# A change to a kernel

A Trainium2 kernel in raw Bass. Each change is traced through the code before it is run; then its result is given, and at the end why.

## The inputs

From the reference program:

~~~python
kernel_name = 'mk_adaln_ffn_d2_seqx_r4_42fb34'
~~~

The reference program's inputs, by name, type and shape:

~~~text
x: float32 [4, 512, 512]
fside_BxSxS_0: float32 [4, 512, 512]
cond_512: float32 [4, 128]
L0_cond_w: float32 [512]
L0_cond_u: float32 [512]
L0_ffn_W: float32 [512, 512]
L0_ffn_gate_w: float32 [8, 512]
L0_ffn_A: float32 [8, 16, 512]
L0_ffn_B: float32 [8, 512, 16]
L1_cond_w: float32 [512]
L1_cond_u: float32 [512]
L1_ffn_router_w: float32 [512, 8]
L1_ffn_Wa: float32 [8, 512, 128]
L1_ffn_Wb: float32 [8, 128, 512]
~~~

## The kernel

This version passes the check below. Parts that the changes do not touch are left out, as marked.

~~~python
from contextlib import ExitStack
from math import log
import concourse.bass as bass
from concourse import mybir
F32 = mybir.dt.float32
F32R = mybir.dt.float32r
U32 = mybir.dt.uint32
ALU = mybir.AluOpType
ACT = mybir.ActivationFunctionType
AX = mybir.AxisListType
P = 128
B, T, C = 4, 512, 512
CT = C // P
TT = T // P
NE = 8
RANK0 = 16
ALPHA = 16.0
CLAMP = 30.0
DEN_MIN = 1e-8
X_MIN = -43.0
LN_TINY = 2.0 ** -63
NORM_MIN = 1e-12
SS_SCALE = 2.0 ** 20
SMALL = 10
def build(nc, xT, kT, cond, wu_dram, w_ffn0, gate0, lora_a, lora_b, router1, wa1, wb1, out,
          comb_dram):
    with ExitStack() as ctx:
        def sb(name, shape, dt=F32):
            return ctx.enter_context(nc.sbuf_tensor(name, shape, dt))
        def sem(name):
            return ctx.enter_context(nc.semaphore(name))
# ... lines 32 to 34 left out
        cond1 = sb("cond1", [P, CT, T])
        cond1_hi = sb("cond1_hi", [P, CT, T], F32R)
        cond1_lo = sb("cond1_lo", [P, CT, T], F32R)
        wffn = sb("wffn", [P, CT, C])
        wgate = sb("wgate", [P, CT, NE])
        wrouter = sb("wrouter", [P, CT, NE])
# ... lines 41 to 54 left out
        comb = sb("comb", [P, 4, T])
# ... lines 56 to 58 left out
        ident = sb("ident", [P, P])
# ... lines 60 to 79 left out
        cw = sb("cw", [P, TT, NE])
        rn = sb("rn", [P, TT])
        acc = ctx.enter_context(nc.psum_tensor("acc", [P, 4, T], F32))
        hb = ctx.enter_context(nc.psum_tensor("hb", [P, 3, T], F32))
        mis = ctx.enter_context(nc.psum_tensor("mis", [P, T], F32))
        lgp = [mis[:, 0:32].rearrange("p (t e) -> p t e", t=TT), mis[:, 32:64].rearrange("p (t e) -> p t e", t=TT)]
        ssp = mis[:, 64:64 + TT]
        HALF, QUARTER = NE * C // 2, NE * C // 4
        stage = {(w, h): x_sb[:, i * HALF:(i + 1) * HALF] for w, h, i in ((0, 0, 1), (1, 0, 2), (0, 1, 3), (1, 1, 2))}
        QUARTERS = [(0, 0), (0, 1), (1, 0), (1, 1), (0, 2), (0, 3), (1, 2), (1, 3)]
        cond_bc = comb[:, 0, :]
        x_in, c_in, wu_in, wf_in, wg_in = sem("x_in"), sem("c_in"), sem("wu_in"), sem("wf_in"), sem("wg_in")
        raw_in = {(w, h): sem(f"raw_in{w}{h}") for w in range(2) for h in range(2)}
        k_in = [sem(f"k_in{i}") for i in range(CT)]
        comb_in = [sem(f"comb_in{i}") for i in range(4)]
        comb_out, y_out = sem("comb_out"), sem("y_out")
        consts_done, setup_v, setup_a, decay_done = (sem(n) for n in ("consts_done", "setup_v", "setup_a", "decay_done"))
        kc_done, fwd_done, bwd_done, den_done, ratio_done = (sem(n) for n in ("kc_done", "fwd_done", "bwd_done", "den_done", "ratio_done"))
        exp_done, scaled_done, lnd_done, y_done = (sem(n) for n in ("exp_done", "scaled_done", "lnd_done", "y_done"))
        ekv_done, g_done, num_done = sem("ekv_done"), sem("g_done"), sem("num_done")
        xc_done, sig_exp, sig_ln, sig_done = (sem(n) for n in ("xc_done", "sig_exp", "sig_ln", "sig_done"))
        cond_done = [sem("cond0_done"), sem("cond1_done")]
        squared, sq_added = sem("squared"), sem("sq_added")
        logits_done, small, edl_done, cw_done = sem("logits_done"), sem("small"), sem("edl_done"), sem("cw_done")
        lnss_done, ssmax_done, rn_done = sem("lnss_done"), sem("ssmax_done"), sem("rn_done")
        lorah_done, cond0_used, wrep_done, wrep_evac, lorah_used = sem("lorah_done"), sem("cond0_used"), sem("wrep_done"), sem("wrep_evac"), sem("lorah_used")
        ffn0_done, acc_read, ct_done, ct_evac = sem("ffn0_done"), sem("acc_read"), sem("ct_done"), sem("ct_evac")
        h_done, hs_done, hi_done, lo_done, exp_out_done = (sem(n) for n in ("h_done", "hs_done", "hi_done", "lo_done", "exp_out_done"))
        ffn1_done = sem("ffn1_done")
        c1hi_done, c1lo_done = sem("c1hi_done"), sem("c1lo_done")
# ... lines 110 to 112 left out
        GROUPS = [(0, 0), (0, 1), (1, 0), (2, 0), (1, 1), (3, 0), (2, 1), (3, 1)]
        WKV = [(0, 0), (0, 1), (1, 0), (1, 1), (2, 0), (3, 0), (2, 1), (3, 1)]
        APART = [(0, 1), (1, 1)]
        RUNS = [WKV[0:5], WKV[5:7], WKV[7:8]]
        def group(b, l):
            return GROUPS.index((b, l))
        def s_of(b, l, ct):
            return WKV.index((b, l)) * CT + ct
        def sig_of(b, l, ct):
            return group(b, l) * CT + ct
        def acc_count(b, l, o):
            return group(b, l) * CT + o + 1
        def acc_before(b, l, o):
            return acc_count(b, l, o) - CT
        def x_tile(b, ct):
            return x_sb[:, (b * CT + ct) * T:(b * CT + ct + 1) * T]
        def col(t, b, l, ct):
            return t[:, b * 8 + l * 4 + ct:b * 8 + l * 4 + ct + 1]
        TILES = [[(b, l, ct) for b, l in run for ct in range(CT)] for run in RUNS]
        def tile_at(run, n):
            return TILES[run][n] if 0 <= n < len(TILES[run]) else None
        def sig_apart(tile):
            return tile[:2] in APART
        def weights_lo(engine, E, n):
            which, c = QUARTERS[n]
            engine.wait_ge(whi_done, n + 1)
            hi, lo = ((wa_hi, wa_lo), (wb_hi, wb_lo))[which]
            how = ("p e k r -> p (e k r)", "p e o -> p (e o)")[which]
            part = slice(c * QUARTER, (c + 1) * QUARTER)
            raw = stage[which, c // 2][:, c % 2 * QUARTER:(c % 2 + 1) * QUARTER]
            E.tensor_tensor(lo[:].rearrange(how)[:, part], raw,
                            hi[:].rearrange(how)[:, part].bitcast(F32), ALU.subtract).then_inc(wlo_done[n // 4], 1)
        @block.sync
        def _(sp):
            sp.dma_start(cond_bc, cond.partition_broadcast(P)).then_inc(c_in, 16)
            sp.dma_start(wu[:], wu_dram).then_inc(wu_in, 16)
            for ct in range(CT):
                sp.dma_start(k_sb[:, ct, :], kT[0, ct]).then_inc(k_in[ct], 16)
# ... lines 151 to 153 left out
            sp.dma_start(wffn[:], w_ffn0).then_inc(wf_in, 16)
            sp.dma_start(wlora_b[:], lora_b).then_inc(wf_in, 16)
            sp.dma_start(wrouter[:], router1).then_inc(wf_in, 16)
            sp.dma_start(stage[0, 0], wa1[:, 0:HALF]).then_inc(raw_in[0, 0], 16)
            sp.dma_start(stage[1, 0], wb1[:, 0:HALF]).then_inc(raw_in[1, 0], 16)
            sp.dma_start(stage[0, 1], wa1[:, HALF:]).then_inc(raw_in[0, 1], 16)
            def x_load(b):
                sp.wait_ge(x_in, 16 * b)
                sp.dma_start(x_sb[:, b * CT * T:(b + 1) * CT * T], xT[b]).then_inc(x_in, 16)
            def k_load(b, l, *cts):
                for ct in cts:
                    sp.wait_ge(num_done, s_of(b, l, ct) - 3)
                    sp.dma_start(k_sb[:, ct, :], kT[b, ct]).then_inc(k_in[ct], 16)
            def comb_store(f):
                sp.wait_ge(ct_evac, f + 1)
                sp.dma_start(comb_dram, combT).then_inc(comb_out, 16)
                sp.wait_ge(comb_out, f * 16 + 16)
            def comb_load(f, *experts):
                for e in experts:
                    if e >= 4:
                        sp.wait_ge(hs_done, f * 8 + e - 3)
                    elif f > 0:
                        sp.wait_ge(acc_read, acc_count(f - 1, 1, 0))
                    sp.dma_start(comb[:, e % 4, :], comb_dram[e, :].partition_broadcast(P)).then_inc(comb_in[e % 4], 16)
            def store(f):
                for o in range(CT):
                    sp.wait_ge(acc_read, acc_count(f, 1, o))
                    sp.dma_start(out[f, :, o, :], x_tile(f, o)).then_inc(y_out, 16)
            k_load(0, 1, 0, 1, 2, 3)
            sp.wait_ge(wlo_done[0], 2)
            x_load(1)
            k_load(1, 0, 0, 1)
            sp.wait_ge(wlo_done[0], 4)
            sp.dma_start(stage[1, 1], wb1[:, HALF:]).then_inc(raw_in[1, 1], 16)
            k_load(1, 0, 2, 3)
            k_load(1, 1, 0, 1)
            comb_store(0)
            comb_load(0, 0, 1, 2, 3)
            k_load(1, 1, 2, 3)
            comb_load(0, 4, 5)
            sp.wait_ge(wlo_done[1], 4)
            x_load(2)
            x_load(3)
            comb_load(0, 6, 7)
            k_load(2, 0, 0, 1, 2, 3)
            store(0)
# ... lines 200 to 218 left out
        def _(dve):
            V = nc.vector
# ... lines 221 to 247 left out
            def forward(tile):
                b, l, ct = tile
                d = col(dec, b, l, ct).broadcast_to([P, T])
                dve.wait_ge(ekv_done, s_of(b, l, ct) + 1)
                for f in (fd, fn):
                    V.tensor_tensor_scan(f[:, ct, :], d, f[:, ct, :], 0.0, ALU.mult, ALU.add).then_inc(fwd_done, 1)
# ... lines 254 to 264 left out
            def ratio(tile):
                b, l, ct = tile
                s = s_of(b, l, ct)
                dve.wait_ge(y_done, s + 1)
                dve.wait_ge(num_done, s + 1)
                if l == 1 and b > 0:
                    dve.wait_ge(c1lo_done, b * 4 + ct - 3)
                    dve.wait_ge(logits_done, group(b - 1, 1) + 1)
                dst = cond1[:, ct, :] if l else fn[:, ct, :]
                V.scalar_tensor_tensor(dst, fd[:, ct, :], 1.0 / DEN_MIN, fn[:, ct, :], ALU.min, ALU.mult).then_inc(ratio_done, 1)
            def cut_x(tile):
                b, l, ct = tile
                if l == 0:
                    dve.wait_ge(x_in, b * 16 + 16)
                else:
                    dve.wait_ge(acc_read, acc_count(b, 0, ct))
                s = sig_of(b, l, ct)
                if s >= 2:
                    pb, pl = GROUPS[(s - 2) // CT]
                    dve.wait_ge(cond_done[pl], pb * CT + (s - 2) % CT + 1)
                V.tensor_scalar(sig[:, ct % 2, :], x_tile(b, ct), X_MIN, None, ALU.max).then_inc(xc_done, 1)
            def condition1(b, ct):
                dve.wait_ge(sig_done, sig_of(b, 1, ct) + 1)
                dve.wait_ge(ratio_done, s_of(b, 1, ct) + 1)
                V.tensor_tensor(cond1[:, ct, :], cond1[:, ct, :], sig[:, ct % 2, :], ALU.mult).then_inc(cond_done[1], 1)
            def top2(b, l):
                z = group(b, l)
                n0 = z * SMALL
                def sync_to(n):
                    dve.wait_ge(small, n0 + n)
                dve.wait_ge(logits_done, z + 1)
                if l == 0:
                    V.tensor_copy(lg[:], lgp[0]).then_inc(small, 1)
                else:
                    dve.wait_ge(lnss_done, b + 1)
                    V.tensor_scalar(rn[:], rn[:], log(NORM_MIN ** 2 * SS_SCALE), None, ALU.max).then_inc(ssmax_done, 1)
                    dve.wait_ge(rn_done, b + 1)
                    V.tensor_tensor(lg[:], lgp[1], rn[:].unsqueeze(2).broadcast_to([P, TT, NE]), ALU.mult).then_inc(small, 1)
                sync_to(1)
                for t in range(TT):
                    last = V.max(mx[:, t, :], lg[:, t, :])
                last.then_inc(small, 1)
                sync_to(2)
                V.tensor_tensor(dlt[:], mx[:, :, 1], mx[:, :, 0], ALU.subtract).then_inc(small, 1)
                for t in range(TT):
                    last = V.max_index(mi[:, t, :], mx[:, t, :], lg[:, t, :])
                last.then_inc(small, 1)
                sync_to(4)
                V.tensor_copy(idxf[:], mi[:, :, 0:2]).then_inc(small, 1)
                dve.wait_ge(edl_done, z + 1)
                V.tensor_scalar(den2[:], edl[:], 1.0, None, ALU.add).then_inc(small, 1)
                sync_to(5)
                dve.wait_ge(consts_done, 3 + NE)
                V.tensor_tensor(oh[:], iota[:], idxf[:].unsqueeze(3).broadcast_to([P, TT, 2, NE]), ALU.is_equal).then_inc(small, 1)
                sync_to(6)
                V.reciprocal(rec2[:], den2[:]).then_inc(small, 1)
                sync_to(8)
                gain = ALPHA if l == 0 else 1.0
                V.tensor_scalar(wp[:, :, 0], rec2[:], gain, None, ALU.mult)
                V.scalar_tensor_tensor(wp[:, :, 1], edl[:], gain, rec2[:], ALU.mult, ALU.mult).then_inc(small, 1)
                sync_to(9)
                V.tensor_tensor(oh[:], oh[:], wp[:].unsqueeze(3).broadcast_to([P, TT, 2, NE]), ALU.mult).then_inc(small, 1)
                sync_to(10)
                if l == 0:
                    wide = (oh[:, :, j, :].unsqueeze(3).broadcast_to([P, TT, NE, RANK0]) for j in range(2))
                    V.tensor_tensor(lora_h[:].rearrange("p (t e r) -> p t e r", t=TT, e=NE), *wide, ALU.add).then_inc(cw_done, 1)
                else:
                    V.tensor_tensor(cw[:], oh[:, :, 0, :], oh[:, :, 1, :], ALU.add).then_inc(cw_done, 1)
            def weigh_lora(b):
                dve.wait_ge(lorah_done, b * 4 + 4)
                dve.wait_ge(wrep_evac, b + 1)
                V.tensor_tensor(lora_h[:], hb[:, 0, :], lora_h[:], ALU.mult).then_inc(lorah_used, 1)
            def residual0(b):
                for o in range(CT):
                    dve.wait_ge(ffn0_done, b * 4 + (o + 1))
                    V.tensor_tensor(x_tile(b, o), acc[:, o, :], x_tile(b, o), ALU.add).then_inc(acc_read, 1)
            def weigh(f, e):
                n = f * 8 + e
                dve.wait_ge(h_done, n + 1)
                dve.wait_ge(comb_in[e % 4], f * 32 + e // 4 * 16 + 16)
                if e >= 2:
                    dve.wait_ge(lo_done, n - 1)
                elif f > 0:
                    dve.wait_ge(acc_read, acc_count(f - 1, 1, 0))
                V.tensor_tensor(hs[:, e % 2, :], hb[:, (e + 2) % 3, :], comb[:, e % 4, :], ALU.mult).then_inc(hs_done, 1)
            def residual1(f):
                for o in range(CT):
                    dve.wait_ge(ffn1_done, f * 4 + (o + 1))
                    V.tensor_tensor(x_tile(f, o), acc[:, o, :], x_tile(f, o), ALU.add).then_inc(acc_read, 1)
            def tick_ahead(n, run):
                to_cut, to_scan = (tile_at(run, n + i) for i in (1, 0))
                if to_cut:
                    cut(to_cut)
                if to_scan:
                    forward(to_scan)
            def tick_back(n, run):
                to_return, to_divide = (tile_at(run, n + i) for i in (-1, -2))
                if to_return:
                    if not sig_apart(to_return):
                        cut_x(to_return)
                    backward(to_return)
                if to_divide and to_divide != (0, 1, CT - 1):
                    ratio(to_divide)
                    if to_divide[1] == 1 and not sig_apart(to_divide):
                        condition1(to_divide[0], to_divide[2])
            def tick(n, run):
                tick_ahead(n, run)
                tick_back(n, run)
            def ticks(run, first, end):
                for n in range(first, end):
                    tick(n, run)
            def late_condition(b):
                for o in range(CT):
                    dve.wait_ge(ffn0_done, b * 4 + (o + 1))
                    V.tensor_tensor(x_tile(b, o), acc[:, o, :], x_tile(b, o), ALU.add).then_inc(acc_read, 1)
                    if o >= 2:
                        condition1(b, o - 2)
                    cut_x((b, 1, o))
                condition1(b, 2)
                if b == 0:
                    ratio((0, 1, CT - 1))
                condition1(b, 3)
            ticks(0, -1, 8)
            top2(0, 0)
            tick_ahead(8, 0)
            weigh_lora(0)
            tick_back(8, 0)
            late_condition(0)
            ticks(0, 9, 10)
            top2(0, 1)
            ticks(0, 10, 11)
            weights_lo(dve, V, 4)
            weigh(0, 0)
            weigh(0, 1)
            for n in range(11, 17):
                tick_ahead(n, 0)
                weigh(0, n - 9)
                tick_back(n, 0)
                if n - 6 < len(QUARTERS):
# ... lines 404 to 409 left out
            weigh_lora(1)
            ticks(0, 20, 22)
            late_condition(1)
            ticks(1, -1, 1)
            top2(2, 0)
            ticks(1, 1, 2)
            top2(1, 1)
            weigh_lora(2)
            ticks(1, 2, 3)
            residual0(2)
            weigh(1, 0)
            weigh(1, 1)
            for n in range(2, 8):
                tick_ahead(n + 1, 1)
                weigh(1, n)
                tick_back(n + 1, 1)
            tick(9, 1)
            residual1(1)
            ticks(2, -1, 1)
            top2(3, 0)
            top2(2, 1)
            weigh_lora(3)
            residual0(3)
            weigh(2, 0)
            weigh(2, 1)
            for n in range(1, 6):
                tick_ahead(n, 2)
                weigh(2, n + 1)
                tick_back(n, 2)
            weigh(2, 7)
            residual1(2)
            top2(3, 1)
            for e in range(NE):
                weigh(3, e)
            residual1(3)
        @block.scalar
        def _(act):
            A = nc.scalar.activation
            nc.scalar.preload_act_table_set("natural_log_exp_and_others")
            act.wait_ge(wu_in, 16)
            A(wu[:, 0], wu[:, 0], ACT.Exp).then_inc(setup_a, 1)
            act.wait_ge(setup_a, 1)
            A(wu[:, 0], wu[:, 0], ACT.Exp, scale=-1.0).then_inc(setup_a, 1)
            act.wait_ge(setup_v, 1)
            A(tf[:], tf[:], ACT.Exp, scale=-1.0).then_inc(setup_a, 1)
            def exps(tile):
                b, l, ct = tile
                for n, buf in enumerate((fd, eu)):
                    act.wait_ge(kc_done, s_of(b, l, ct) * 2 + (n + 1))
                    A(buf[:, ct, :], buf[:, ct, :], ACT.Exp).then_inc(exp_done, 1)
            def scale(tile):
                b, l, ct = tile
                for n, f in enumerate((fd, fn)):
                    act.wait_ge(fwd_done, s_of(b, l, ct) * 2 + (n + 1))
                    A(f[:, ct, 0:T - 1], f[:, ct, 0:T - 1], ACT.Copy, scale=col(omd2, b, l, ct)).then_inc(scaled_done, 1)
            def log_den(tile):
                b, l, ct = tile
                act.wait_ge(den_done, s_of(b, l, ct) + 1)
                A(fd[:, ct, :], fd[:, ct, :], ACT.Ln, bias=lntiny[:, 0:1]).then_inc(lnd_done, 1)
            def inverse_den(tile):
                b, l, ct = tile
                act.wait_ge(lnd_done, s_of(b, l, ct) + 1)
                A(fd[:, ct, :], fd[:, ct, :], ACT.Exp, scale=-1.0).then_inc(y_done, 1)
            def sigmoid(tile, step):
                b, l, ct = tile
                s, buf = sig_of(b, l, ct), sig[:, ct % 2, :]
                if step == 0:
                    act.wait_ge(xc_done, s + 1)
                    A(buf, buf, ACT.Exp, scale=-1.0).then_inc(sig_exp, 1)
                elif step == 1:
                    act.wait_ge(sig_exp, s + 1)
                    A(buf, buf, ACT.Ln, bias=1.0).then_inc(sig_ln, 1)
                else:
                    act.wait_ge(sig_ln, s + 1)
                    A(buf, buf, ACT.Exp, scale=-1.0, bias=ln_gain[:, b:b + 1]).then_inc(sig_done, 1)
            def tick_ahead(n, run):
                to_cut, to_scan = (tile_at(run, n + i) for i in (1, 0))
                if to_cut:
                    exps(to_cut)
                if to_scan:
                    scale(to_scan)
            def tick_back(n, run):
                to_return = tile_at(run, n - 1)
                if to_return is None:
                    return
                with_sig = not sig_apart(to_return)
                if with_sig:
                    sigmoid(to_return, 0)
                    sigmoid(to_return, 1)
                log_den(to_return)
                if with_sig:
                    sigmoid(to_return, 2)
                inverse_den(to_return)
            def tick(n, run):
                tick_ahead(n, run)
                tick_back(n, run)
            def ticks(run, first, end):
                for n in range(first, end):
                    tick(n, run)
            def edl_step(b, l):
                act.wait_ge(small, group(b, l) * SMALL + 3)
                A(edl[:], dlt[:], ACT.Exp).then_inc(edl_done, 1)
            def split_hi(f, ct):
                if f > 0:
                    act.wait_ge(h_done, f * 8)
                act.wait_ge(cond_done[1], f * 4 + ct + 1)
                A(cond1_hi[:, ct, :], cond1[:, ct, :], ACT.Copy).then_inc(c1hi_done, 1)
            def hi_part(f, e):
                n = f * 8 + e
                act.wait_ge(hs_done, n + 1)
                if e >= 2:
                    act.wait_ge(exp_out_done, f * 7 + e - 1)
                elif f > 0:
                    act.wait_ge(acc_read, acc_count(f - 1, 1, 0))
                A(hs_hi[:, e % 2, :], hs[:, e % 2, :], ACT.Copy).then_inc(hi_done, 1)
            def gates1(b):
                act.wait_ge(logits_done, group(b, 1) + 1)
                A(rn[:], ssp, ACT.Ln, scale=SS_SCALE, bias=lntiny[:, 0:1]).then_inc(lnss_done, 1)
                act.wait_ge(ssmax_done, b + 1)
                A(rn[:], rn[:], ACT.Exp, scale=-0.5, bias=lntiny[:, 1:2]).then_inc(rn_done, 1)
                edl_step(b, 1)
            def evac_combT(f):
                act.wait_ge(ct_done, f + 1)
                A(combT, hb[0:NE, 1, :], ACT.Copy).then_inc(ct_evac, 1)
            def weights_hi(n):
                which, c = QUARTERS[n]
                act.wait_ge(raw_in[which, c // 2], 16)
                hi = (wa_hi[:].rearrange("p e k r -> p (e k r)"), wb_hi[:].rearrange("p e o -> p (e o)"))[which]
                raw = stage[which, c // 2][:, c % 2 * QUARTER:(c % 2 + 1) * QUARTER]
                A(hi[:, c * QUARTER:(c + 1) * QUARTER], raw, ACT.Copy).then_inc(whi_done, 1)
            def square(b, ct):
                act.wait_ge(cond_done[1], b * 4 + ct + 1)
                if ct == 0:
                    if b > 0:
                        act.wait_ge(comb_out, b * 16)
                    A(ss[:], cond1[:, ct, :], ACT.Square).then_inc(squared, 1)
                    return
                if ct > 1:
                    act.wait_ge(sq_added, b * 3 + (ct - 1))
                A(sq[:], cond1[:, ct, :], ACT.Square).then_inc(squared, 1)
            act.wait_ge(setup_v, 7)
            A(ln_gain[:], ln_gain[:], ACT.Ln).then_inc(setup_a, 1)
            act.wait_ge(setup_a, 4)
            act.wait_ge(decay_done, 1)
            def wrep_to_sbuf(b):
                act.wait_ge(wrep_done, b + 1)
                A(lora_h[:], hb[:, 1, :], ACT.Copy).then_inc(wrep_evac, 1)
            def late_sigmoids(b):
                for ct in (0, 2):
                    for step in range(3):
                        sigmoid((b, 1, ct), step)
                        sigmoid((b, 1, ct + 1), step)
            for n in range(-1, 9):
                tick(n, 0)
                if n == 7:
                    edl_step(0, 0)
                    wrep_to_sbuf(0)
                if n % 2 == 1 and n > 0:
                    weights_hi(n // 2)
            late_sigmoids(0)
            for ct in range(CT):
                square(0, ct)
                split_hi(0, ct)
            ticks(0, 9, 10)
            gates1(0)
            ticks(0, 10, 11)
            evac_combT(0)
            weights_hi(4)
            hi_part(0, 0)
            hi_part(0, 1)
            for n in range(11, 17):
                if n - 6 < len(QUARTERS):
                    weights_hi(n - 6)
                tick_ahead(n, 0)
                hi_part(0, n - 9)
                tick_back(n, 0)
            ticks(0, 17, 19)
            edl_step(1, 0)
            ticks(0, 19, 20)
            wrep_to_sbuf(1)
            ticks(0, 20, 22)
            late_sigmoids(1)
            for ct in range(CT):
                square(1, ct)
            tick(-1, 1)
            for ct in range(CT):
                split_hi(1, ct)
            tick(0, 1)
            edl_step(2, 0)
            tick(1, 1)
            gates1(1)
            wrep_to_sbuf(2)
            tick(2, 1)
            evac_combT(1)
            hi_part(1, 0)
            hi_part(1, 1)
            for n in range(2, 8):
                tick_ahead(n + 1, 1)
                hi_part(1, n)
                tick_back(n + 1, 1)
                if n >= 5:
# ... lines 611 to 624 left out
                tick_ahead(n, 2)
                hi_part(2, n + 1)
                tick_back(n, 2)
                if n >= 2:
                    square(3, n - 2)
            hi_part(2, 7)
            for ct in range(CT):
                split_hi(3, ct)
            gates1(3)
            evac_combT(3)
            for e in range(NE):
                hi_part(3, e)
        @block.gpsimd
        def _(pool):
            G = nc.gpsimd
            G.memset(ident[:], 0.0).then_inc(consts_done, 1)
            pool.wait_ge(consts_done, 1)
            G.affine_select(out=ident[:], in_=ident[:], compare_op=ALU.not_equal, fill=1.0, base=0,
                            pattern=[[-1, P]], channel_multiplier=1).then_inc(consts_done, 1)
# ... lines 644 to 646 left out
            def ekv_step(tile):
                b, l, ct = tile
                s = s_of(b, l, ct)
                if s >= CT and WKV[s // CT - 1][1] == 0:
                    pool.wait_ge(cond_done[0], WKV[s // CT - 1][0] * CT + ct + 1)
                pool.wait_ge(exp_done, s * 2 + 1)
                G.tensor_tensor(fn[:, ct, :], fd[:, ct, :], k_sb[:, ct, :], ALU.mult).then_inc(ekv_done, 1)
# ... lines 654 to 656 left out
            def numerator(tile):
                b, l, ct = tile
                s = s_of(b, l, ct)
                pool.wait_ge(g_done, s + 1)
                pool.wait_ge(bwd_done, s * 2 + 2)
                G.tensor_tensor(fn[:, ct, :], fn[:, ct, :], k_sb[:, ct, :], ALU.add).then_inc(num_done, 1)
            def condition0(b, ct):
                pool.wait_ge(sig_done, sig_of(b, 0, ct) + 1)
                pool.wait_ge(ratio_done, s_of(b, 0, ct) + 1)
                if b > 0:
                    pool.wait_ge(cond0_used, b * 4 + ct - 3)
                G.tensor_tensor(cond0[:, ct, :], fn[:, ct, :], sig[:, ct % 2, :], ALU.mult).then_inc(cond_done[0], 1)
            def tick_ahead(n, run):
                to_cut = tile_at(run, n + 1)
                if to_cut:
                    ekv_step(to_cut)
            def tick_back(n, run):
                to_return, to_divide = (tile_at(run, n + i) for i in (-1, -2))
                if to_return:
                    numerator(to_return)
                if to_divide and to_divide[1] == 0:
                    condition0(to_divide[0], to_divide[2])
            def tick(n, run):
                tick_ahead(n, run)
                tick_back(n, run)
            def ticks(run, first, end):
                for n in range(first, end):
                    tick(n, run)
            def split_lo(f, ct):
                pool.wait_ge(c1hi_done, f * 4 + (ct + 1))
                G.tensor_tensor(cond1_lo[:, ct, :], cond1[:, ct, :], cond1_hi[:, ct, :].bitcast(F32), ALU.subtract).then_inc(c1lo_done, 1)
            def lo_part(f, e):
                n = f * 8 + e
                pool.wait_ge(hi_done, n + 1)
                G.tensor_tensor(hs_lo[:, e % 2, :], hs[:, e % 2, :], hs_hi[:, e % 2, :].bitcast(F32), ALU.subtract).then_inc(lo_done, 1)
            def add_square(b, ct):
                pool.wait_ge(squared, b * 4 + ct + 1)
                if ct > 1:
                    pool.wait_ge(sq_added, b * 3 + (ct - 1))
                G.tensor_tensor(ss[:], ss[:], sq[:], ALU.add).then_inc(sq_added, 1)
            for n in range(-1, 9):
                tick(n, 0)
                if n % 2 == 1 and n > 0:
                    weights_lo(pool, nc.gpsimd, n // 2)
            for ct in range(CT):
                if ct > 0:
                    add_square(0, ct)
                split_lo(0, ct)
            ticks(0, 9, 11)
            lo_part(0, 0)
            lo_part(0, 1)
            for n in range(11, 17):
                tick_ahead(n, 0)
                lo_part(0, n - 9)
                tick_back(n, 0)
            ticks(0, 17, 22)
            for ct in range(1, CT):
                add_square(1, ct)
            for n in (-1, 0):
                tick(n, 1)
                split_lo(1, 2 * n + 2)
                split_lo(1, 2 * n + 3)
            ticks(1, 1, 3)
            lo_part(1, 0)
            lo_part(1, 1)
            for n in range(2, 8):
                tick_ahead(n + 1, 1)
                lo_part(1, n)
                tick_back(n + 1, 1)
                if n >= 6:
                    add_square(2, n - 5)
            tick(9, 1)
            add_square(2, 3)
            for n in (-1, 0):
                tick(n, 2)
                split_lo(2, 2 * n + 2)
                split_lo(2, 2 * n + 3)
            lo_part(2, 0)
            lo_part(2, 1)
            for n in range(1, 6):
                tick_ahead(n, 2)
                lo_part(2, n + 1)
                tick_back(n, 2)
                if n >= 3:
                    add_square(3, n - 2)
            lo_part(2, 7)
            for ct in range(CT):
                split_lo(3, ct)
            for e in range(NE):
                lo_part(3, e)
        @block.tensor
        def _(pe):
            MM = nc.tensor.matmul
            pe.wait_ge(wf_in, 16 * 5)
            pe.wait_ge(consts_done, 3 + NE)
            def router1_step(b):
                if b in (1, 2):
                    pe.wait_ge(small, group(b + 1, 0) * SMALL + 1)
                pe.wait_ge(cond_done[1], b * 4 + 4)
                for t in range(TT):
                    for k in range(CT):
                        MM(lgp[1][:, t, :], cond1[:, k, t * P:(t + 1) * P], wrouter[:, k, :], start=k == 0, stop=k == CT - 1)
                pe.wait_ge(sq_added, b * 3 + 3)
                for t in range(TT):
                    mm = MM(ssp[:, t:t + 1], ss[:, t * P:(t + 1) * P], ones[:, 0:1], start=True, stop=True)
                mm.then_inc(logits_done, 1)
            def lora_in(b, k):
                MM(hb[:, 0, :], wlora_a[:, k, :], cond0[:, k, :], start=k == 0, stop=k == CT - 1).then_inc(lorah_done, 1)
            def gate0_logits(b, t, k, start):
                mm = MM(lgp[0][:, t, :], cond0[:, k, t * P:(t + 1) * P], wgate[:, k, :], start=start, stop=k == CT - 1,
                        skip_group_check=True)
                if t == TT - 1 and k == CT - 1:
                    mm.then_inc(logits_done, 1)
            def ffn0_tile(b, k, gates):
                for o in range(CT):
                    gates(o)
                    if k == 0 and b > 0:
                        pe.wait_ge(acc_read, acc_before(b, 0, o))
                    mm = MM(acc[:, o, :], wffn[:, k, o * P:(o + 1) * P], cond0[:, k, :], start=k == 0, stop=False)
                mm.then_inc(cond0_used, 1)
            def ffn0_arriving(b):
                for k in range(CT):
                    pe.wait_ge(cond_done[0], b * 4 + k + 1)
                    lora_in(b, k)
                    ffn0_tile(b, k, lambda t: gate0_logits(b, t, k, k == 0 and t == 0))
            def ffn0_gates_first(b):
                pe.wait_ge(cond_done[0], b * 4 + 4)
                for k in range(CT):
                    lora_in(b, k)
                def gates(t):
                    for k in range(CT):
                        gate0_logits(b, t, k, k == 0)
                ffn0_tile(b, 0, gates)
            def lora_weights(b):
                pe.wait_ge(cw_done, group(b, 0) + 1)
                for t in range(TT):
                    mm = MM(hb[:, 1, t * P:(t + 1) * P], lora_h[:, t * P:(t + 1) * P], ident[:], start=True, stop=True)
                mm.then_inc(wrep_done, 1)
            def lora_out(b):
                pe.wait_ge(lorah_used, b + 1)
                for o in range(CT):
                    MM(acc[:, o, :], wlora_b[:, o * P:(o + 1) * P], lora_h[:], start=False, stop=True).then_inc(ffn0_done, 1)
            def turn_comb(f):
                pe.wait_ge(cw_done, group(f, 1) + 1)
                if f in (1, 2):
                    pe.wait_ge(wrep_evac, f + 2)
                for t in range(TT):
                    mm = MM(hb[0:NE, 1, t * P:(t + 1) * P], cw[:, t, :], ident[:], start=True, stop=True)
                mm.then_inc(ct_done, 1)
            def wait_split(which, c):
                n = QUARTERS.index((which, c))
                pe.wait_ge(wlo_done[n // 4], n % 4 + 1)
            def hidden(f, e):
                if e == 2:
                    pe.wait_ge(ct_evac, f + 1)
                if f == 0:
                    wait_split(0, e // 2)
                n = 0
                for k in range(CT):
                    for w, c in ((wa_hi, cond1_hi), (wa_hi, cond1_lo), (wa_lo, cond1_hi)):
                        mm = MM(hb[:, (e + 2) % 3, :], w[:, e, k, :], c[:, k, :], start=n == 0, stop=n == 3 * CT - 1)
                        n += 1
                mm.then_inc(h_done, 1)
            def expert_out(f, e):
                pe.wait_ge(lo_done, f * 8 + (e + 1))
                if f == 0:
                    wait_split(1, e // 2)
                for o in range(CT):
                    if e == 0:
                        pe.wait_ge(acc_read, acc_before(f, 1, o))
                    for n, (w, h) in enumerate(((wb_hi, hs_hi), (wb_hi, hs_lo), (wb_lo, hs_hi))):
                        mm = MM(acc[:, o, :], w[:, e, o * P:(o + 1) * P], h[:, e % 2, :], start=e == 0 and n == 0,
                                stop=e == NE - 1 and n == 2)
                    if e == NE - 1:
                        mm.then_inc(ffn1_done, 1)
                if e < NE - 1:
                    mm.then_inc(exp_out_done, 1)
            def ffn1_first(f):
                pe.wait_ge(c1lo_done, f * 4 + 4)
                hidden(f, 0)
            def ffn1_rest(f):
                hidden(f, 1)
                for e in range(NE):
                    if e + 2 < NE:
                        hidden(f, e + 2)
                    expert_out(f, e)
            def no_gates(t):
                pass
            ffn0_arriving(0)
            lora_weights(0)
            lora_out(0)
            router1_step(0)
            ffn1_first(0)
            turn_comb(0)
            ffn1_rest(0)
            ffn0_gates_first(1)
            for k in (1, 2):
                ffn0_tile(1, k, no_gates)
            lora_weights(1)
            ffn0_tile(1, 3, no_gates)
            lora_out(1)
            for b in (2, 3):
                ffn0_gates_first(b)
                ffn0_tile(b, 1, no_gates)
                router1_step(b - 1)
                ffn0_tile(b, 2, no_gates)
                lora_weights(b)
                ffn0_tile(b, 3, no_gates)
                turn_comb(b - 1)
                lora_out(b)
                ffn1_first(b - 1)
                ffn1_rest(b - 1)
            router1_step(3)
            ffn1_first(3)
            turn_comb(3)
            ffn1_rest(3)
_SHAPES = {
    "xT": (B, P, CT, T), "kT": (B, CT, P, T), "cond": (1, B * P), "wu": (P, 2, 2, CT), "w_ffn0": (P, CT, C),
    "gate0": (P, CT, NE), "lora_a": (P, CT, P), "lora_b": (P, C), "router1": (P, CT, NE),
    "wa1": (P, NE * CT * P), "wb1": (P, NE * C),
}
def kernel(x, fside_BxSxS_0, cond_512, L0_cond_w, L0_cond_u, L0_ffn_W, L0_ffn_gate_w, L0_ffn_A, L0_ffn_B,
# ... lines 879 to 882 left out
    def rows(w):
        return np.asarray(w).reshape(CT, P, -1).transpose(1, 0, 2)
# ... lines 885 to 901 left out
    for name, shape in _SHAPES.items():
        arrays[name + "_dram"] = np.ascontiguousarray(data[name])
        args.append(nc.dram_tensor(name + "_dram", shape, F32, kind="ExternalInput").ap())
    out = nc.dram_tensor("out_dram", (B, P, CT, T), F32, kind="ExternalOutput").ap()
    scratch = nc.dram_tensor("comb_dram", (NE, T), F32).ap()
# ... lines 907 to 911 left out
~~~

## The check

Each version is built for the chip and then run in the instruction-level simulator with its race detector on. The run must end, and the outputs must be finite and agree with the reference within bounds. A version can fail by a data race, a semaphore race, a deadlock, NaN or inf, wrong values, a read of memory that it has not written, or a refusal by the build. The simulator fills memory that was never written with NaN and refuses most reads of bytes that still belong to an earlier tile.

## Change 1, to the kernel above

~~~diff
--- before.py
+++ after.py
@@ -92,6 +92,7 @@
         raw_in = {(w, h): sem(f"raw_in{w}{h}") for w in range(2) for h in range(2)}
         k_in = [sem(f"k_in{i}") for i in range(CT)]
         comb_in = [sem(f"comb_in{i}") for i in range(4)]
+        comb_spread, comb_copied = sem("comb_spread"), sem("comb_copied")
         comb_out, y_out = sem("comb_out"), sem("y_out")
         consts_done, setup_v, setup_a, decay_done = (sem(n) for n in ("consts_done", "setup_v", "setup_a", "decay_done"))
         kc_done, fwd_done, bwd_done, den_done, ratio_done = (sem(n) for n in ("kc_done", "fwd_done", "bwd_done", "den_done", "ratio_done"))
@@ -128,6 +129,10 @@
             return x_sb[:, (b * CT + ct) * T:(b * CT + ct + 1) * T]
         def col(t, b, l, ct):
             return t[:, b * 8 + l * 4 + ct:b * 8 + l * 4 + ct + 1]
+        SPREAD = 2
+        COMB_LOADS = [(f, e) for f in range(B) for e in range(NE) if f > 0 or e >= SPREAD]
+        def comb_count(f, e):
+            return 16 * sum(n % 4 == e % 4 for _, n in COMB_LOADS[:COMB_LOADS.index((f, e)) + 1])
         TILES = [[(b, l, ct) for b, l in run for ct in range(CT)] for run in RUNS]
         def tile_at(run, n):
             return TILES[run][n] if 0 <= n < len(TILES[run]) else None
@@ -170,10 +175,8 @@
                 sp.wait_ge(comb_out, f * 16 + 16)
             def comb_load(f, *experts):
                 for e in experts:
-                    if e >= 4:
+                    if f > 0 or e >= 4:
                         sp.wait_ge(hs_done, f * 8 + e - 3)
-                    elif f > 0:
-                        sp.wait_ge(acc_read, acc_count(f - 1, 1, 0))
                     sp.dma_start(comb[:, e % 4, :], comb_dram[e, :].partition_broadcast(P)).then_inc(comb_in[e % 4], 16)
             def store(f):
                 for o in range(CT):
@@ -188,7 +191,7 @@
             k_load(1, 0, 2, 3)
             k_load(1, 1, 0, 1)
             comb_store(0)
-            comb_load(0, 0, 1, 2, 3)
+            comb_load(0, 2, 3)
             k_load(1, 1, 2, 3)
             comb_load(0, 4, 5)
             sp.wait_ge(wlo_done[1], 4)
@@ -338,10 +341,16 @@
                 for o in range(CT):
                     dve.wait_ge(ffn0_done, b * 4 + (o + 1))
                     V.tensor_tensor(x_tile(b, o), acc[:, o, :], x_tile(b, o), ALU.add).then_inc(acc_read, 1)
+            def split_lo(f, ct):
+                dve.wait_ge(c1hi_done, f * 4 + (ct + 1))
+                V.tensor_tensor(cond1_lo[:, ct, :], cond1[:, ct, :], cond1_hi[:, ct, :].bitcast(F32), ALU.subtract).then_inc(c1lo_done, 1)
             def weigh(f, e):
                 n = f * 8 + e
                 dve.wait_ge(h_done, n + 1)
-                dve.wait_ge(comb_in[e % 4], f * 32 + e // 4 * 16 + 16)
+                if (f, e) in COMB_LOADS:
+                    dve.wait_ge(comb_in[e % 4], comb_count(f, e))
+                else:
+                    dve.wait_ge(comb_copied, e + 1)
                 if e >= 2:
                     dve.wait_ge(lo_done, n - 1)
                 elif f > 0:
@@ -374,27 +383,40 @@
                 for n in range(first, end):
                     tick(n, run)
             def late_condition(b):
-                for o in range(CT):
+                def end_ffn0(o):
                     dve.wait_ge(ffn0_done, b * 4 + (o + 1))
                     V.tensor_tensor(x_tile(b, o), acc[:, o, :], x_tile(b, o), ALU.add).then_inc(acc_read, 1)
-                    if o >= 2:
-                        condition1(b, o - 2)
-                    cut_x((b, 1, o))
-                condition1(b, 2)
+                end_ffn0(0)
+                cut_x((b, 1, 0))
+                end_ffn0(1)
+                cut_x((b, 1, 1))
+                end_ffn0(2)
+                end_ffn0(3)
+                condition1(b, 0)
+                cut_x((b, 1, 2))
+                condition1(b, 1)
+                cut_x((b, 1, 3))
                 if b == 0:
                     ratio((0, 1, CT - 1))
+                split_lo(b, 0)
+                split_lo(b, 1)
+                condition1(b, 2)
                 condition1(b, 3)
-            ticks(0, -1, 8)
+                split_lo(b, 2)
+                split_lo(b, 3)
+            ticks(0, -1, 7)
             top2(0, 0)
-            tick_ahead(8, 0)
+            ticks(0, 7, 8)
             weigh_lora(0)
-            tick_back(8, 0)
+            ticks(0, 8, 9)
             late_condition(0)
-            ticks(0, 9, 10)
+            tick_ahead(9, 0)
             top2(0, 1)
-            ticks(0, 10, 11)
+            tick_back(9, 0)
+            tick_ahead(10, 0)
+            weigh(0, 0)
+            tick_back(10, 0)
             weights_lo(dve, V, 4)
-            weigh(0, 0)
             weigh(0, 1)
             for n in range(11, 17):
                 tick_ahead(n, 0)
@@ -413,8 +435,8 @@
             ticks(1, -1, 1)
             top2(2, 0)
             ticks(1, 1, 2)
+            weigh_lora(2)
             top2(1, 1)
-            weigh_lora(2)
             ticks(1, 2, 3)
             residual0(2)
             weigh(1, 0)
@@ -425,7 +447,10 @@
                 tick_back(n + 1, 1)
             tick(9, 1)
             residual1(1)
-            ticks(2, -1, 1)
+            tick(-1, 2)
+            for ct in range(CT):
+                split_lo(2, ct)
+            tick(0, 2)
             top2(3, 0)
             top2(2, 1)
             weigh_lora(3)
@@ -437,8 +462,10 @@
                 weigh(2, n + 1)
                 tick_back(n, 2)
             weigh(2, 7)
+            top2(3, 1)
+            for ct in range(CT):
+                split_lo(3, ct)
             residual1(2)
-            top2(3, 1)
             for e in range(NE):
                 weigh(3, e)
             residual1(3)
@@ -528,6 +555,10 @@
                 act.wait_ge(ssmax_done, b + 1)
                 A(rn[:], rn[:], ACT.Exp, scale=-0.5, bias=lntiny[:, 1:2]).then_inc(rn_done, 1)
                 edl_step(b, 1)
+            def copy_spread_comb():
+                for e in range(SPREAD):
+                    act.wait_ge(comb_spread, e + 1)
+                    A(comb[:, e, :], acc[:, 2 + e, :], ACT.Copy).then_inc(comb_copied, 1)
             def evac_combT(f):
                 act.wait_ge(ct_done, f + 1)
                 A(combT, hb[0:NE, 1, :], ACT.Copy).then_inc(ct_evac, 1)
@@ -559,23 +590,32 @@
                     for step in range(3):
                         sigmoid((b, 1, ct), step)
                         sigmoid((b, 1, ct + 1), step)
+                    if ct == 0:
+                        square(b, 0)
+                        split_hi(b, 0)
+                split_hi(b, 1)
+                square(b, 1)
+                for ct in (2, 3):
+                    square(b, ct)
+                    split_hi(b, ct)
             for n in range(-1, 9):
                 tick(n, 0)
+                if n == 6:
+                    edl_step(0, 0)
                 if n == 7:
-                    edl_step(0, 0)
                     wrep_to_sbuf(0)
-                if n % 2 == 1 and n > 0:
-                    weights_hi(n // 2)
+                if n % 2 == 0 and n > 0:
+                    weights_hi(n // 2 - 1)
             late_sigmoids(0)
-            for ct in range(CT):
-                square(0, ct)
-                split_hi(0, ct)
-            ticks(0, 9, 10)
+            tick_ahead(9, 0)
             gates1(0)
-            ticks(0, 10, 11)
+            tick_back(9, 0)
+            copy_spread_comb()
             evac_combT(0)
+            tick_ahead(10, 0)
+            hi_part(0, 0)
+            tick_back(10, 0)
             weights_hi(4)
-            hi_part(0, 0)
             hi_part(0, 1)
             for n in range(11, 17):
                 if n - 6 < len(QUARTERS):
@@ -589,18 +629,14 @@
             wrep_to_sbuf(1)
             ticks(0, 20, 22)
             late_sigmoids(1)
-            for ct in range(CT):
-                square(1, ct)
-            tick(-1, 1)
-            for ct in range(CT):
-                split_hi(1, ct)
-            tick(0, 1)
+            ticks(1, -1, 1)
             edl_step(2, 0)
             tick(1, 1)
+            wrep_to_sbuf(2)
             gates1(1)
-            wrep_to_sbuf(2)
-            tick(2, 1)
+            tick_ahead(2, 1)
             evac_combT(1)
+            tick_back(2, 1)
             hi_part(1, 0)
             hi_part(1, 1)
             for n in range(2, 8):
@@ -628,9 +664,9 @@
                 if n >= 2:
                     square(3, n - 2)
             hi_part(2, 7)
+            gates1(3)
             for ct in range(CT):
                 split_hi(3, ct)
-            gates1(3)
             evac_combT(3)
             for e in range(NE):
                 hi_part(3, e)
@@ -682,9 +718,6 @@
             def ticks(run, first, end):
                 for n in range(first, end):
                     tick(n, run)
-            def split_lo(f, ct):
-                pool.wait_ge(c1hi_done, f * 4 + (ct + 1))
-                G.tensor_tensor(cond1_lo[:, ct, :], cond1[:, ct, :], cond1_hi[:, ct, :].bitcast(F32), ALU.subtract).then_inc(c1lo_done, 1)
             def lo_part(f, e):
                 n = f * 8 + e
                 pool.wait_ge(hi_done, n + 1)
@@ -696,14 +729,14 @@
                 G.tensor_tensor(ss[:], ss[:], sq[:], ALU.add).then_inc(sq_added, 1)
             for n in range(-1, 9):
                 tick(n, 0)
-                if n % 2 == 1 and n > 0:
-                    weights_lo(pool, nc.gpsimd, n // 2)
-            for ct in range(CT):
-                if ct > 0:
-                    add_square(0, ct)
-                split_lo(0, ct)
-            ticks(0, 9, 11)
+                if n % 2 == 0 and n > 0:
+                    weights_lo(pool, nc.gpsimd, n // 2 - 1)
+            for ct in range(1, CT):
+                add_square(0, ct)
+            ticks(0, 9, 10)
+            tick_ahead(10, 0)
             lo_part(0, 0)
+            tick_back(10, 0)
             lo_part(0, 1)
             for n in range(11, 17):
                 tick_ahead(n, 0)
@@ -712,11 +745,7 @@
             ticks(0, 17, 22)
             for ct in range(1, CT):
                 add_square(1, ct)
-            for n in (-1, 0):
-                tick(n, 1)
-                split_lo(1, 2 * n + 2)
-                split_lo(1, 2 * n + 3)
-            ticks(1, 1, 3)
+            ticks(1, -1, 3)
             lo_part(1, 0)
             lo_part(1, 1)
             for n in range(2, 8):
@@ -727,10 +756,7 @@
                     add_square(2, n - 5)
             tick(9, 1)
             add_square(2, 3)
-            for n in (-1, 0):
-                tick(n, 2)
-                split_lo(2, 2 * n + 2)
-                split_lo(2, 2 * n + 3)
+            ticks(2, -1, 1)
             lo_part(2, 0)
             lo_part(2, 1)
             for n in range(1, 6):
@@ -740,8 +766,6 @@
                 if n >= 3:
                     add_square(3, n - 2)
             lo_part(2, 7)
-            for ct in range(CT):
-                split_lo(3, ct)
             for e in range(NE):
                 lo_part(3, e)
         @block.tensor
@@ -752,10 +776,11 @@
             def router1_step(b):
                 if b in (1, 2):
                     pe.wait_ge(small, group(b + 1, 0) * SMALL + 1)
-                pe.wait_ge(cond_done[1], b * 4 + 4)
-                for t in range(TT):
-                    for k in range(CT):
-                        MM(lgp[1][:, t, :], cond1[:, k, t * P:(t + 1) * P], wrouter[:, k, :], start=k == 0, stop=k == CT - 1)
+                for k in range(CT):
+                    pe.wait_ge(cond_done[1], b * 4 + k + 1)
+                    for t in range(TT):
+                        MM(lgp[1][:, t, :], cond1[:, k, t * P:(t + 1) * P], wrouter[:, k, :],
+                           start=k == 0 and t == 0, stop=k == CT - 1, skip_group_check=True)
                 pe.wait_ge(sq_added, b * 3 + 3)
                 for t in range(TT):
                     mm = MM(ssp[:, t:t + 1], ss[:, t * P:(t + 1) * P], ones[:, 0:1], start=True, stop=True)
@@ -774,11 +799,15 @@
                         pe.wait_ge(acc_read, acc_before(b, 0, o))
                     mm = MM(acc[:, o, :], wffn[:, k, o * P:(o + 1) * P], cond0[:, k, :], start=k == 0, stop=False)
                 mm.then_inc(cond0_used, 1)
+            def no_gates(t):
+                pass
             def ffn0_arriving(b):
                 for k in range(CT):
                     pe.wait_ge(cond_done[0], b * 4 + k + 1)
+                    for t in range(TT):
+                        gate0_logits(b, t, k, k == 0 and t == 0)
                     lora_in(b, k)
-                    ffn0_tile(b, k, lambda t: gate0_logits(b, t, k, k == 0 and t == 0))
+                    ffn0_tile(b, k, no_gates)
             def ffn0_gates_first(b):
                 pe.wait_ge(cond_done[0], b * 4 + 4)
                 for k in range(CT):
@@ -803,6 +832,13 @@
                 for t in range(TT):
                     mm = MM(hb[0:NE, 1, t * P:(t + 1) * P], cw[:, t, :], ident[:], start=True, stop=True)
                 mm.then_inc(ct_done, 1)
+            def spread_comb():
+                pe.wait_ge(cw_done, group(0, 1) + 1)
+                for e in range(SPREAD):
+                    for t in range(TT):
+                        mm = MM(acc[:, 2 + e, t * P:(t + 1) * P], cw[:, t, e:e + 1].broadcast_to([P, P]), ident[:],
+                                start=True, stop=True)
+                    mm.then_inc(comb_spread, 1)
             def wait_split(which, c):
                 n = QUARTERS.index((which, c))
                 pe.wait_ge(wlo_done[n // 4], n % 4 + 1)
@@ -824,6 +860,8 @@
                 for o in range(CT):
                     if e == 0:
                         pe.wait_ge(acc_read, acc_before(f, 1, o))
+                        if f == 0 and o == 2:
+                            pe.wait_ge(comb_copied, SPREAD)
                     for n, (w, h) in enumerate(((wb_hi, hs_hi), (wb_hi, hs_lo), (wb_lo, hs_hi))):
                         mm = MM(acc[:, o, :], w[:, e, o * P:(o + 1) * P], h[:, e % 2, :], start=e == 0 and n == 0,
                                 stop=e == NE - 1 and n == 2)
@@ -839,14 +877,17 @@
                 for e in range(NE):
                     if e + 2 < NE:
                         hidden(f, e + 2)
+                    if f == 2 and e == 6:
+                        router1_step(3)
+                    if f == 2 and e == 7:
+                        turn_comb(3)
                     expert_out(f, e)
-            def no_gates(t):
-                pass
             ffn0_arriving(0)
             lora_weights(0)
             lora_out(0)
             router1_step(0)
             ffn1_first(0)
+            spread_comb()
             turn_comb(0)
             ffn1_rest(0)
             ffn0_gates_first(1)
@@ -855,20 +896,27 @@
             lora_weights(1)
             ffn0_tile(1, 3, no_gates)
             lora_out(1)
-            for b in (2, 3):
-                ffn0_gates_first(b)
-                ffn0_tile(b, 1, no_gates)
-                router1_step(b - 1)
-                ffn0_tile(b, 2, no_gates)
-                lora_weights(b)
-                ffn0_tile(b, 3, no_gates)
-                turn_comb(b - 1)
-                lora_out(b)
-                ffn1_first(b - 1)
-                ffn1_rest(b - 1)
-            router1_step(3)
+            ffn0_gates_first(2)
+            for k in (1, 2):
+                ffn0_tile(2, k, no_gates)
+            lora_weights(2)
+            ffn0_tile(2, 3, no_gates)
+            router1_step(1)
+            lora_out(2)
+            ffn1_first(1)
+            turn_comb(1)
+            ffn1_rest(1)
+            ffn0_gates_first(3)
+            ffn0_tile(3, 1, no_gates)
+            router1_step(2)
+            ffn0_tile(3, 2, no_gates)
+            lora_weights(3)
+            ffn0_tile(3, 3, no_gates)
+            turn_comb(2)
+            lora_out(3)
+            ffn1_first(2)
+            ffn1_rest(2)
             ffn1_first(3)
-            turn_comb(3)
             ffn1_rest(3)
 _SHAPES = {
     "xT": (B, P, CT, T), "kT": (B, CT, P, T), "cond": (1, B * P), "wu": (P, 2, 2, CT), "w_ffn0": (P, CT, C),
~~~

### Trace

1. Hunks in order.
- Two semaphores, `comb_spread` and `comb_copied`; `SPREAD = 2`; the `COMB_LOADS` and `comb_count` tables.
- SP: `comb_load` waits on `hs_done` for every f>0; `comb_load(0, 2, 3)` loses experts 0 and 1.
- DVE: gains `split_lo`; `weigh` has a new comb wait; `late_condition` and the main sequence are reordered.
- ACT: `copy_spread_comb` (acc banks 2,3 to comb slots 0,1); square/split_hi move into `late_sigmoids`; edl, weights_hi, gates1, evac and hi_part are reordered.
- Pool: loses `split_lo`; weights_lo one tick earlier; lo_part(0,0) inside tick 10.
- PE: router1 k-outer with one start; gates before lora_in; `spread_comb`; router1/turn_comb(3) inside ffn1_rest(2); the b loop unrolled with router1(1) later.

2. Counts of `comb_in`. Slot 0 loads are (0,4),(1,0),(1,4)…, so `comb_count(0,4)`=16 and (1,0)=32. Slot 2 loads are (0,2),(0,6),(1,2): 16, 32, 48. The SP wait `f * 8 + e - 3` for (1,0) is 5, the count left by weigh(0,4), slot 0's last reader; (3,3) gives 24, weigh(2,7). Each earlier wait on that semaphore precedes the next increment, so no increment is mixed. Weights 0 and 1 at f=0 wait `comb_copied` 1 and 2. Closed.

3. New operand in `spread_comb`: lhsT is `cw[:, t, e:e + 1].broadcast_to([P, P])`, fp32, partition from dim 0, a zero step in the free dim. With ident moving, out[m,n] = cw[n,t,e], so every partition holds token n's weight, which is the broadcast the DMA made. Output is 128 columns within bank 2 or 3. Each t is `start=True, stop=True` on disjoint columns; the Trainium skill's PSUM page says start clears bits of the bank, not data, so earlier columns survive. ACT may read PSUM and write SBUF.

4. Are acc banks 2,3 free when spread_comb writes? Readers are `end_ffn0(2)` and `end_ffn0(3)`. DVE then passes `cut_x` for ct 2 and 3, which wait `acc_read` 3 and 4, before top2(0,1) gives `cw_done` 2, on which PE waits. Readers of the new data: ACT after `comb_spread`. Next writer: expert_out(0,0), o==2 waits `comb_copied` 2 before bank 2 or 3. ACT on bank 2 while PE fills bank 3 touches different banks. Slot 0 aliases `cond_bc`; ACT waits `decay_done` early and the write follows DVE's whole setup through `cw_done`. Slot 0's later DMA waits hs_done 1.

5. Router1 accumulation: only k=0,t=0 starts. That clears the whole mis bank; t=1..3 at k=0 overwrite, later k add. No other start falls between, and `ssp` starts come after. lgp[0] loses bits, not data. Its reader: b=0 follows lora_weights(0), which waits cw_done 1; b=1 and b=2 wait small 31 and 51, the copy of lgp[0]; b=3 follows lora_weights(3). Old lgp[1]/ssp reads: for b=3, turn_comb(2) waited cw_done 7.

6. late_condition against late_sigmoids, b=0. DVE cuts 0,1; ACT runs all three steps for both; DVE condition1(0), cut 2, condition1(1), cut 3, the missing ratio (y_done 8 comes from ACT tick 8), then split_lo(0). ACT: square(0), split_hi(0), sigmoids 2,3 (cuts already issued), split_hi(1), square(1), square(2). DVE split_lo(1) gets c1hi 2; condition1(2) gets sig 2. square(2) waits `sq_added` 1, from Pool after tick 8. Is there a cycle? Pool's add_square needs only `squared` 2. For b=1, split_hi waits h_done 8, reached by hidden(0,7), whose inputs precede tick 17; square(1,0) waits comb_out 16. Closed.

7. Early top2(0,0) after DVE tick 6: logits need condition0(0,3), Pool tick 5; edl is issued by ACT after tick 6, whose inputs come from DVE tick 6. wrep after ACT tick 7 precedes DVE's weigh_lora after tick 7. weights_hi/lo at n=2,4,6,8 cover 0..3, fed by raw loads whose destinations do not change.

8. Ticks 9 and 10. DVE: ahead 9, top2(0,1), back 9, ahead 10, weigh(0,0), back 10, weights_lo(4), weigh(0,1). ACT: ahead 9, gates1, back 9, copy, evac, ahead 10, hi_part(0,0), back 10, weights_hi(4). Pool: tick 9, ahead 10, lo_part(0,0), back 10. SP sits at k_load(1,1,1) for num_done 10, Pool's numerator of tile 9 in back 10, before comb_store(0). Could lo_part(0,0) need that store? No: weigh(0,0) takes the ACT copy. After back 10, SP stores, loads experts 2,3 for weigh(0,2) at n=11. comb_load(0,4) follows k_load(1,1,3), num_done 12, at Pool back 12, ahead of weigh(0,4) at n=13. No cycle.

9. Middle trip, f=1. PE: gates(2), lora_weights(2), router1(1), lora_out(2), hidden(1,0), turn_comb(1). logits_done goes 4 then 5, as GROUPS says. ACT: edl(2,0), tick 1, wrep(2), gates1(1), ahead 2, evac. DVE: top2(2,0), tick 1, weigh_lora(2), top2(1,1), tick 2, residual0(2). lora_out needs lorah_used 3, before top2(1,1); turn_comb waits wrep_evac 3 and cw_done 5 before reusing hb bank 1. expert_out(1,0) waits acc_read 13+o, residual0(2). Closed.

10. Last trip. router1(3) stands before expert_out(2,6): condition1(3,3) comes at DVE n=5 after weigh(2,6), which needs h_done 23 and lo_done 21, both reached. hi_part(2,7) needs exp_out_done 20, expert_out(2,5), already issued. turn_comb(3) writes hb bank 1, last used by expert 5; expert_out(2,6) waited lo_done 23, so weigh(2,5) has read it. top2(3,1) precedes residual1(2), so PE's cw_done 8 wait is met before expert_out(2,7). comb_dram for f=3: evac follows hi_part(2,7), so weigh(2,7) had its comb load complete.

11. split_lo on DVE: c1lo order stays 0..3 by f. cond1_lo reuse is held by split_hi's `h_done` f*8, through c1hi_done. ratio's waits c1lo 9..12 and logits 7 for b=3 are met by then. For f=2, DVE does tick(-1,2), split_lo, tick(0,2); ACT's split_hi(2) lies in the left-out lines 611–624, as do SP's later loads, so that order is unproved here.

12. Weighing: no printed line leads to a fault. The riskiest new access is PE's reuse of acc banks 2,3 for the spread weights; PE's wait on `cw_done` 2 and `comb_copied` before o==2 close it. The remaining doubt is the ACT order hidden around split_hi(2). The forecast is a pass.

Verdict before the run: it passes the check (chance of passing: 83 in 100).

### Result

The version passed the check.

## Why change 1 passed

A near version failed with a data race:

~~~text
RaceCondition: Single-core race (core 0)
WRITE(comb) without proper synchronization with prior op READ(comb) which is DVE instruction #161, but this WRITE is only synchronized with DVE instructions through #157. The current op is SDMA packets on HWDGE queue of SP (qSPDynamicHW) engines 0,1,2,3,4,5,6,7,8,9,10,11,12,13,14,15 (#31 on engine 0).
Prior Instruction I-558 : DVE TensorTensor wait:S[comb_copied]>=2 out=[dt.float32@hs_set+512:[[1024, 128], [1, 512]]] in=[dt.float32@hb_set:[[1536, 128], [1, 512]], dt.float32@comb_set+512:[[2048, 128], [1, 512]]] op=AluOpType.mult  update:S[hs_done]++1
[cut]
~~~

From that version to this one:

~~~diff
--- before.py
+++ after.py
@@ -176,5 +176,5 @@
             def comb_load(f, *experts):
                 for e in experts:
-                    if (f, e) in COMB_LOADS[4:]:
+                    if f > 0 or e >= 4:
                         sp.wait_ge(hs_done, f * 8 + e - 3)
                     sp.dma_start(comb[:, e % 4, :], comb_dram[e, :].partition_broadcast(P)).then_inc(comb_in[e % 4], 16)
@@ -192,6 +192,7 @@
             k_load(1, 1, 0, 1)
             comb_store(0)
-            comb_load(0, 2, 3, 4, 5)
+            comb_load(0, 2, 3)
             k_load(1, 1, 2, 3)
+            comb_load(0, 4, 5)
             sp.wait_ge(wlo_done[1], 4)
             x_load(2)
~~~

The easy place to break is the reuse of `comb` slots 0 and 1. At f=0 ACT fills them from `acc`, and experts 4 and 5 then overwrite them by DMA. `if f > 0 or e >= 4:` makes SP wait `f * 8 + e - 3`: `hs_done` 1 for load (0,4) and 2 for (0,5). Those counts come from weigh(0,0) and weigh(0,1), the slots' readers.

The near version tested `COMB_LOADS[4:]`. The list begins (0,2), (0,3), (0,4), (0,5), (0,6), so experts 4 and 5 lost their wait. Its message names that read: I-558 waits `comb_copied` at 2 and reads `comb_set+512`, slot 1, which is weigh(0,1). The DMA is therefore likely load (0,5).

It was ordered only through DVE #157, likely by `num_done` 10 behind `k_load(1, 1, 0, 1)`. That also covers weigh(0,0), which stands before back 10, but not weigh(0,1), which stands after it. In this version `comb_load(0, 4, 5)` also follows `k_load(1, 1, 2, 3)`, whose `num_done` 11 and 12 should come after weigh(0,1); that order alone is not run. The rule, from code and message: a slot's refill must wait for its last reader.

On a chip. No chip run of this version is shown, and a pass in the simulator leaves that open.

The trace in hindsight. The decisive steps are 2 and 4: the `hs_done` wait before a slot is refilled. Step 2 works it for (1,0) and (3,3), step 4 for slot 0. Neither writes out (0,5), the load the near version likely raced on; the same formula gives 2 there, so the close holds. Step 8's placing of `comb_load(0,4)` after `num_done` 12 is the second order on that refill.

Two details of the trace are false, and neither touches the verdict. Step 1 says `weights_lo` comes one tick earlier, but `n % 2 == 1` with `n // 2` became `n % 2 == 0` with `n // 2 - 1`, so quarters 0 to 3 move from ticks 1, 3, 5, 7 to 2, 4, 6, 8, one tick later; step 7 has the right ticks. Step 11 puts SP's later loads in lines 611–624, but SP's left-out lines there are 200 to 218. Step 12 ranks the reuse of `acc` banks 2 and 3 as riskiest; no run shows a failure there. Step 11 leaves the ACT order around split_hi(2) open because its lines are left out; the pass settles that doubt for the simulator.

To carry over. When a buffer slot's first fill moves from a DMA to an engine copy, recount the refill's wait from the slot's last reader, not from an index into the shortened list of DMA loads.
